# A change to a kernel

A Trainium2 kernel in raw Bass. Each change is traced through the code before it is run; then its result is given, and at the end why.

## The inputs

From the reference program:

~~~python
kernel_name = 'mk_macaron_d1_jaxref_r8_92c561'
_drawn_inputs = setup_inputs
def setup_inputs(seed: int=0):
    np.random.seed(seed)
    _w = jnp.asarray
    def _L0_attn_setup():
        import jax, jax.numpy as jnp
        import numpy as np
        B, L, D_INNER, N_STATE, DT_RANK = (2, 128, 256, 16, 64)
        key = jax.random.key(seed)
        k0, k1, k2, k3 = jax.random.split(key, 4)
        x = jax.random.normal(k0, (B, L, D_INNER), dtype=jnp.float32)
        W_x = jax.random.normal(k1, (DT_RANK + 2 * N_STATE, D_INNER), dtype=jnp.float32) * 0.02
        W_dt = jax.random.uniform(k2, (D_INNER, DT_RANK), minval=-0.1, maxval=0.1, dtype=jnp.float32)
        inv_dt_min = float(np.log(np.expm1(0.001)))
        inv_dt_max = float(np.log(np.expm1(0.1)))
        b_dt = jax.random.uniform(k3, (D_INNER,), minval=inv_dt_min, maxval=inv_dt_max, dtype=jnp.float32)
        A_log = jnp.log(jnp.broadcast_to(jnp.arange(1, N_STATE + 1, dtype=jnp.float32), (D_INNER, N_STATE)))
        D = jnp.ones((D_INNER,), dtype=jnp.float32)
        return {'x': x, 'W_x': W_x, 'W_dt': W_dt, 'b_dt': b_dt, 'A_log': A_log, 'D': D}
    _L0_attn_in = _L0_attn_setup()
    def _L0_ffn_setup():
        import jax, jax.numpy as jnp
        import numpy as np
        SEQ, BS, D, F, E = (128, 2, 256, 256, 8)
        key = jax.random.key(seed)
        ks = jax.random.split(key, 8)
        s = 0.02
        return {'hidden_states': jax.random.normal(ks[0], (SEQ, BS, D), jnp.float32), 'router_w': jax.random.normal(ks[1], (D, E), jnp.float32) * s, 'gate_w': jax.random.normal(ks[2], (E, D, F), jnp.float32) * s, 'up_w': jax.random.normal(ks[3], (E, D, F), jnp.float32) * s, 'down_w': jax.random.normal(ks[4], (E, F, D), jnp.float32) * s, 'shared_gate_w': jax.random.normal(ks[5], (D, F), jnp.float32) * s, 'shared_up_w': jax.random.normal(ks[6], (D, F), jnp.float32) * s, 'shared_down_w': jax.random.normal(ks[7], (F, D), jnp.float32) * s}
    _L0_ffn_in = _L0_ffn_setup()
    _d = {'L0_attn_x': _L0_attn_in['x'], 'L0_attn_W_x': _L0_attn_in['W_x'], 'L0_attn_W_dt': _L0_attn_in['W_dt'], 'L0_attn_b_dt': _L0_attn_in['b_dt'], 'L0_attn_A_log': _L0_attn_in['A_log'], 'L0_attn_D': _L0_attn_in['D'], 'L0_ffn_router_w': _L0_ffn_in['router_w'], 'L0_ffn_gate_w': _L0_ffn_in['gate_w'], 'L0_ffn_up_w': _L0_ffn_in['up_w'], 'L0_ffn_down_w': _L0_ffn_in['down_w'], 'L0_ffn_shared_gate_w': _L0_ffn_in['shared_gate_w'], 'L0_ffn_shared_up_w': _L0_ffn_in['shared_up_w'], 'L0_ffn_shared_down_w': _L0_ffn_in['shared_down_w']}
    _x0 = _d['L0_attn_x']
    _d['L0_attn_x'] = jax.random.normal(jax.random.fold_in(jax.random.key(seed), 1), (4, 512, 256), dtype=_x0.dtype)
    del _x0
    return _d
def setup_inputs(seed=0):
    import zlib
    import numpy as np
    out = dict(_drawn_inputs(seed))
    spreads = {'L0_attn_D': (1.0, 0.2)}
    factors = {'L0_attn_W_x': 4.722,
     'L0_attn_W_dt': 8.0,
     'L0_attn_b_dt': 7.197,
     'L0_attn_A_log': 6.79,
     'L0_ffn_router_w': 8.0,
     'L0_ffn_gate_w': 8.0,
     'L0_ffn_up_w': 8.0,
     'L0_ffn_down_w': 8.0,
     'L0_ffn_shared_gate_w': 4.54,
     'L0_ffn_shared_up_w': 4.483,
     'L0_ffn_shared_down_w': 4.482}
    for name, (base, spread) in spreads.items():
        noise = np.random.default_rng([zlib.crc32(name.encode()), seed]).standard_normal(out[name].shape)
        drawn = base * np.exp(spread * noise) if base else spread * noise
        out[name] = jnp.asarray(drawn.astype(out[name].dtype))
    for name, factor in factors.items():
        out[name] = (out[name] * factor).astype(out[name].dtype)
    return out
~~~

## The kernel

This version passes the check below. Parts that the changes do not touch are left out, as marked.

~~~python
from contextlib import ExitStack
import concourse.bass as bass
from concourse import mybir
ALU = mybir.AluOpType
ACT = mybir.ActivationFunctionType
AX = mybir.AxisListType
F32 = mybir.dt.float32
BF16 = mybir.dt.bfloat16
I32 = mybir.dt.int32
U32 = mybir.dt.uint32
P = 128
LN_EPS = 1e-5
def macaron_kernel(nc, x, w_xT, w_dtT, b_dt, a_log, d_skip, router_w, gate_w, up_w, down_w,
                   sh_gate_w, sh_up_w, sh_down_w, out):
    BATCH, L, D = x.shape
    E, _, F = gate_w.shape
    R = w_dtT.shape[0]
    N = a_log.shape[1]
    KC = D // P
    LT = L // P
    GT = BATCH * LT
    TOK = GT * P
# ... lines 23 to 25 left out
    SHARED = E
# ... lines 27 to 31 left out
    with ExitStack() as ctx:
        def sb(name, shape, dt=F32):
            return ctx.enter_context(nc.sbuf_tensor(name, shape, dt))
        def sem(name):
            return ctx.enter_context(nc.semaphore(name))
        x_sb = sb("x_sb", [P, GT, D])
        xn = sb("xn", [P, GT, D])
        xnT = sb("xnT", [P, KC, TOK])
        w_gu = sb("w_gu", [P, KC, E + 1, 2 * F])
        w_dn = sb("w_dn", [P, KC, E + 1, D])
        w_rt = sb("w_rt", [P, KC, E])
        w_x = sb("w_x", [P, KC, R + 3 * 2 * N])
        w_dt = sb("w_dt", [R, D])
        b_sb = sb("b_sb", [P, KC])
        d_sb = sb("d_sb", [P, KC])
# ... lines 47 to 49 left out
        dt_sb = sb("dt_sb", [P, KC, TOK])
        dtx = sb("dtx", [P, KC, TOK])
        bc_parts = sb("bc_parts", [96, TOK], BF16)
        ident = sb("ident", [P, P])
        before = sb("before", [P, P], BF16)
        ones = sb("ones", [P, P], BF16)
        pick = sb("pick", [96, 2 * N], BF16)
# ... lines 57 to 74 left out
        n_tiles = sb("n_tiles", [P, E])
        tiles_upto = sb("tiles_upto", [P, E])
        ones_e = sb("ones_e", [P, E])
        start_e = sb("start_e", [P, 2, E])
        slot_m = sb("slot_m", [P, 4, E, GT])
        slot_f = sb("slot_f", [P, GT])
        slot = sb("slot", [P, GT], U32)
        past = sb("past", [P, NR, E])
        expert_f = sb("expert_f", [P, NR])
        expert = sb("expert", [P, NR], I32)
        xg = sb("xg", [P, 4, D])
        tt = sb("tt", [P, 2, 4, P])
        th = sb("th", [P, 2, F])
        q_sb = sb("q_sb", [P, 2, F])
        h_sb = sb("h_sb", [P, 2, F])
        y_sb = sb("y_sb", [P, 4, D])
        da = sb("da", [P, 2, KC, L])
        dbx = sb("dbx", [P, 2, KC, L])
        hs = sb("hs", [P, 2, KC, L])
        gs = sb("gs", [P, 2, KC, L])
        c_sb = sb("c_sb", [P, 2, L])
# ... lines 96 to 114 stand in the diff
        router_in = sem("router_in")
        shared_in = sem("shared_in")
        experts_in = sem("experts_in")
        zeros_set = sem("zeros_set")
        zeros_out = sem("zeros_out")
        consts = sem("consts")
        pool_chain = sem("pool_chain")
        dve_chain = sem("dve_chain")
        ln_stats, ln_rstd, ln_xn, ln_tp, ln_xnT = (sem(f"ln_{s}") for s in ("stats", "rstd", "xn", "tp", "xnT"))
        rt_logits, rt_top, rt_exp, rt_onehot, rt_count, rt_read, rt_slot, rt_expert, rt_scaled, rt_scattered = (
            sem(f"rt_{s}") for s in ("logits", "top", "exp", "onehot", "count", "read", "slot", "expert", "scaled",
                                     "scattered"))
        sh_gu, sh_tanh, sh_mul, sh_hidden, sh_y, sh_x = (
            sem(f"sh_{s}") for s in ("gu", "tanh", "mul", "hidden", "y", "x"))
        ff_gu, ff_tanh, ff_mul, ff_hidden, ff_tp, ff_tpc, ff_y, ff_yc = (
            sem(f"ff_{s}") for s in ("gu", "tanh", "mul", "hidden", "tp", "tpc", "y", "yc"))
        ff_in = [sem(f"ff_in{u}") for u in range(4)]
        ff_out = [sem(f"ff_out{u}") for u in range(4)]
# ... lines 133 to 144 stand in the diff
        @block.sync
        def _(sp):
            def rows_of(b):
                return slice(b * LT, (b + 1) * LT)
            for b in range(BATCH):
                sp.dma_start(x_sb[:, rows_of(b), :], x_rows[:, rows_of(b), :]).then_inc(x_in[b], 16)
                if b == 0:
                    sp.dma_start(w_rt[:], router_w.rearrange("(k p) e -> p k e", p=P)).then_inc(router_in, 16)
            sp.dma_start(w_gu[:, :, SHARED, 0:F], sh_gate_w.rearrange("(k p) f -> p k f", p=P)).then_inc(shared_in, 16)
            sp.dma_start(w_gu[:, :, SHARED, F:], sh_up_w.rearrange("(k p) f -> p k f", p=P)).then_inc(shared_in, 16)
            sp.dma_start(w_dn[:, :, SHARED, :], sh_down_w.rearrange("(k p) f -> p k f", p=P)).then_inc(shared_in, 16)
            sp.wait_ge(zeros_set, 1)
            sp.dma_start(sorted_rows.rearrange("(j p) d -> p j d", p=P),
                         zero_row[:].unsqueeze(1).to_broadcast([P, NR, D])).then_inc(zeros_out, 16)
            for k in range(KC):
                for w, lo in ((gate_w, 0), (up_w, F)):
                    sp.dma_start(w_gu[:, k, 0:E, lo:lo + F],
                                 w[:, k * P:(k + 1) * P, :].rearrange("e p f -> p e f")).then_inc(experts_in, 16)
                sp.dma_start(w_dn[:, k, 0:E, :],
                             down_w[:, k * P:(k + 1) * P, :].rearrange("e p f -> p e f")).then_inc(experts_in, 16)
            sp.dma_start(w_x[:, :, 0:R], w_xT[:, 0:R].rearrange("(k p) r -> p k r", p=P)).then_inc(small_in, 16)
            for c in range(3):
                sp.dma_start(w_x[:, :, R + c * 2 * N:R + (c + 1) * 2 * N],
                             w_xT[:, R:].rearrange("(k p) r -> p k r", p=P)).then_inc(small_in, 16)
            sp.dma_start(w_dt[:], w_dtT).then_inc(small_in, 16)
            sp.dma_start(b_sb[:], b_dt).then_inc(small_in, 16)
            sp.dma_start(d_sb[:], d_skip).then_inc(small_in, 16)
# ... lines 172 to 198 left out
        def _(pool):
            chain = [0]
            def link(ins):
                chain[0] += 1
                ins.then_inc(pool_chain, 1)
                pool.wait_ge(pool_chain, chain[0])
# ... lines 205 to 232 left out
            def scatter(r):
# ... lines 234 to 236 left out
                for i in range(GT):
                    if i % LT == 0:
                        pool.wait_ge(rt_scaled, BATCH * r + i // LT + 1)
                    nc.gpsimd.indirect_dma_start(
                        out=sorted_rows, out_offset=bass.IndirectOffsetOnAxis(ap=slot[:, i:i + 1], axis=0),
                        in_=xn[:, i, :], in_offset=None).then_inc(rt_scattered, 16)
            def gather(r):
                for u in range(4):
                    pool.wait_ge(ff_out[u], 16 * uses(u) * (r + 1))
                for i in range(GT):
                    nc.gpsimd.indirect_dma_start(
                        out=xn[:, i, :], out_offset=None, in_=expert_out,
                        in_offset=bass.IndirectOffsetOnAxis(ap=slot[:, i:i + 1], axis=0)).then_inc(back_in[i], 16)
            def scan(b):
                def step(n0, i2=0):
                    s = N * b + n0 + i2
                    pool.wait_ge(sc_h, KC * s + KC)
                    pool.wait_ge(sc_cc, s + 1)
                    if not (b == 0 and n0 < 2):
                        pool.wait_ge(sc_tp, s - 1)
                    u = n0 % 2
# ... lines 258 to 269 stand in the diff
            gather(0)
            for b in range(BATCH):
                rstd_of(1, b)
            for b in range(BATCH):
                scan(b)
# ... lines 275 to 278 left out
        def _(act):
            def ln_copies(c, b):
                for q in range(2 * b, 2 * b + 2):
                    act.wait_ge(ln_tp, (GT // 2) * c + q + 1)
                    src = (T, Y)[q % 2][:, :].rearrange("p (i k t) -> p i k t", i=2, k=KC)
                    dst = xnT[:, :, 2 * q * P:(2 * q + 2) * P].rearrange("p k (i t) -> p i k t", i=2)
                    nc.scalar.activation(dst, src, ACT.Copy).then_inc(ln_xnT, 1)
            def shared(r):
                for u in range(2 * BATCH * r, 2 * BATCH * (r + 1)):
                    act.wait_ge(sh_gu, u + 1)
                    if u >= 2:
                        act.wait_ge(sh_mul, u - 1)
                    nc.scalar.activation(sh_th[:, u % 2], (H[0], T)[u % 2][:, :], ACT.Tanh, scale=0.5).then_inc(sh_tanh, 1)
            def routed(r):
                def tanh(j0, i4=0):
# ... lines 294 to 296 left out
                    nc.scalar.activation(th[:, j0 % 2], H[j0 % 2][:, 0:F], ACT.Tanh, scale=0.5).then_inc(ff_tanh, 1)
                def copy(j0, i4=0, lo=0, hi=4):
                    act.wait_ge(ff_tp, TS * r + j0 + 2 + i4)
                    nc.scalar.activation(tt[:, (j0 + 1) % 2, lo:hi], T[:, lo * P:hi * P].rearrange("p (a t) -> p a t", t=P),
                                         ACT.Copy).then_inc(ff_tpc, 1)
                copy(-1, lo=2)
                tanh(0)
                copy(0, lo=2)
                tanh(1)
                copy(1)
                with nc.Fori(0, NR - 6, 4, engines=[nc.scalar.engine]) as i4:
                    for j0 in range(2, 6):
                        tanh(j0, i4)
                        copy(j0, i4)
                tanh(NR - 1)
                copy(NR - 1, hi=2)
                copy(NR, hi=2)
# ... lines 314 to 334 stand in the diff
                    s = N * b + n0 + i2
                    u = n0 % 2
                    if not (b == 0 and n0 < 2):
                        act.wait_ge(sc_h, KC * (s - 1))
                    for k in range(KC):
                        nc.scalar.activation(da[:, u, k], dt_sb[:, k, lo:lo + L], ACT.Exp,
                                             scale=a_neg[:, k, bass.ds(n0 + i2, 1)]).then_inc(sc_da, 1)
# ... lines 342 to 354 stand in the diff
            shared(0)
            routed(0)
            act.wait_ge(a_log_in, 16)
# ... lines 358 to 367 stand in the diff
            for b in range(BATCH):
                ln_copies(2, b)
            route(1)
            shared(1)
            routed(1)
        @block.tensor
        def _(pe):
            def ln_transposes(c, b):
                for q in range(2 * b, 2 * b + 2):
                    pe.wait_ge(ln_xn, GT * c + 2 * q + 2)
                    if q >= 2:
                        pe.wait_ge(ln_xnT, (GT // 2) * c + q - 1)
                    dst = (T, Y)[q % 2]
                    for i in range(2):
                        for k in range(KC):
                            last = nc.tensor.transpose(dst[:, (i * KC + k) * P:(i * KC + k + 1) * P],
                                                       xn[:, 2 * q + i, k * P:(k + 1) * P], ident[:])
                    last.then_inc(ln_tp, 1)
            def route(r, b):
                c = 2 * r
                pe.wait_ge(ln_xnT, (GT // 2) * c + 2 * b + 2)
                for i in range(LT * b, LT * (b + 1)):
                    for k in range(KC):
                        last = nc.tensor.matmul(LG[:, i, :], xnT[:, k, i * P:(i + 1) * P], w_rt[:, k, :],
                                                start=(k == 0), stop=(k == KC - 1))
                last.then_inc(rt_logits, 1)
# ... lines 394 to 427 stand in the diff
                    pe.wait_ge(ff_tpc, TS * r + j0 + 1 + i4)
                    if j0 >= 2:
                        pe.wait_ge(ff_hidden, NR * r + j0 - 1 + i4)
                    for k in range(KC):
                        last = nc.tensor.matmul(H[j0 % 2][:, :], tt[:, j0 % 2, 2 + k], w_gu[:, k, bass.ds(e, 1), :].squeeze(1),
                                                start=(k == 0), stop=(k == KC - 1))
                    last.then_inc(ff_gu, 1)
                def turn(j0, i4=0):
                    if j0 >= 0:
                        pe.wait_ge(ff_tpc, TS * r + j0 + 1 + i4)
                    if j0 >= 1:
                        pe.wait_ge(ff_hidden, NR * r + j0 + i4)
                        for k in range(KC):
                            last = nc.tensor.transpose(T[:, k * P:(k + 1) * P], h_sb[:, (j0 - 1) % 2, k * P:(k + 1) * P], ident[:])
                    if j0 + 1 < NR:
                        u = (j0 + 1) % 4
                        pe.wait_ge(ff_in[u], 16 * (uses(u) * r + (j0 + 1) // 4 + 1) + 4 * i4)
                        for k in range(KC):
                            last = nc.tensor.transpose(T[:, (2 + k) * P:(3 + k) * P], xg[:, u, k * P:(k + 1) * P], ident[:])
                    last.then_inc(ff_tp, 1)
                def down(j0, i4=0):
                    e = pe.value_load(expert[0:1, bass.ds(j0 + i4, 1)], min_val=0, max_val=E - 1)
                    pe.wait_ge(ff_tpc, TS * r + j0 + 3 + i4)
                    pe.wait_ge(ff_yc, 1 + NR * r + j0 + i4)
                    for k in range(KC):
                        last = nc.tensor.matmul(Y[:, 0:D], tt[:, j0 % 2, k], w_dn[:, k, bass.ds(e, 1), :].squeeze(1),
                                                start=(k == 0), stop=(k == KC - 1))
                    last.then_inc(ff_y, 1)
# ... lines 456 to 459 left out
                pe.wait_ge(sh_x, GT * (r + 1))
                gate_up(0)
                turn(0)
                gate_up(1)
                turn(1)
                with nc.Fori(0, NR - 6, 4, engines=[nc.tensor.engine]) as i4:
                    for j0 in range(2, 6):
                        gate_up(j0, i4)
                        turn(j0, i4)
                        down(j0 - 2, i4)
                gate_up(NR - 1)
                turn(NR - 1)
                down(NR - 3)
# ... lines 473 to 502 stand in the diff
                        for i in range(LT):
# ... lines 504 to 523 stand in the diff
                    if b > 0 and c != 1:
                        route(c // 2, b - 1)
                if c != 1:
                    route(c // 2, BATCH - 1)
            pe.wait_ge(consts, 1)
            pe.wait_ge(router_in, 16)
            normalised(0)
            pe.wait_ge(shared_in, 16 * 3)
# ... lines 532 to 546 stand in the diff
            shared(1)
            routed(1)
        @block.vector
        def _(dve):
            chain = [0]
            def link(ins):
                chain[0] += 1
                ins.then_inc(dve_chain, 1)
                dve.wait_ge(dve_chain, chain[0])
            def stats_of(c, b):
                for i in range(LT * b, LT * (b + 1)):
                    last = nc.vector.bn_stats(stats[:, i], x_sb[:, i, :])
                link(last)
                for i in range(LT * b, LT * (b + 1)):
                    last = nc.vector.bn_aggr(mv[:, i], stats[:, i])
                last.then_inc(ln_stats, 1)
            def normalise(c, b):
                dve.wait_ge(ln_stats, BATCH * c + b + 1)
                dve.wait_ge(ln_rstd, BATCH * c + b + 1)
                for i in range(LT * b, LT * (b + 1)):
                    nc.vector.tensor_scalar(xn[:, i], x_sb[:, i, :], mv[:, i, 0:1], rstd[:, i:i + 1],
                                            ALU.subtract, ALU.mult).then_inc(ln_xn, 1)
            def route(r):
                dve.wait_ge(rt_logits, BATCH * (r + 1))
                nc.vector.tensor_reduce(top[:], LG, AX.X, ALU.max).then_inc(rt_top, 1)
# ... lines 572 to 579 left out
                flat = "p e i -> p (e i)"
# ... lines 581 to 585 left out
                nc.vector.tensor_tensor(slot_m[:, 1], slot_m[:, 0], RANK, ALU.add).then_inc(rt_read, 1)
# ... lines 587 to 595 left out
                link(nc.vector.tensor_scalar(score[:, 1], score[:, 0], 1.0, None, ALU.add))
                link(nc.vector.reciprocal(score[:, 2], score[:, 1]))
                dve.wait_ge(ln_tp, (GT // 2) * (2 * r + 1))
                for i in range(GT):
                    last = nc.vector.tensor_scalar(xn[:, i], xn[:, i], score[:, 2, i:i + 1], None, ALU.mult)
                    if i % LT == LT - 1:
                        last.then_inc(rt_scaled, 1)
                link(nc.vector.tensor_tensor(past[:], tiles_upto[:].unsqueeze(1).to_broadcast([P, NR, E]),
                                             tile_no[:].unsqueeze(2).to_broadcast([P, NR, E]), ALU.is_le))
                link(nc.vector.tensor_reduce(expert_f[:], past[:], AX.X, ALU.add))
                nc.vector.tensor_scalar(expert[:], expert_f[:], float(E - 1), None, ALU.min).then_inc(rt_expert, 1)
            def shared(r):
                for c2 in range(BATCH):
                    for fo in range(KC):
                        u = 2 * BATCH * r + 2 * c2 + fo
                        dve.wait_ge(sh_tanh, u + 1)
                        nc.vector.scalar_tensor_tensor(out=sh_q[:, fo], in0=sh_th[:, fo], scalar=1.0, in1=(H[0], T)[fo][:, :],
                                                       op0=ALU.add, op1=ALU.mult).then_inc(sh_mul, 1)
                        dve.wait_ge(sh_mul, u + 1)
                        nc.vector.tensor_tensor(sh_h[:, c2 % 2, fo], sh_q[:, fo], (H[1], Y)[fo][:, :], ALU.mult).then_inc(sh_hidden, 1)
# ... lines 616 to 622 stand in the diff
                    u = j0 % 2
                    dve.wait_ge(ff_tanh, NR * r + j0 + 1 + i4)
                    nc.vector.scalar_tensor_tensor(out=q_sb[:, u], in0=th[:, u], scalar=1.0, in1=H[u][:, 0:F],
                                                   op0=ALU.add, op1=ALU.mult).then_inc(ff_mul, 1)
# ... lines 627 to 629 left out
                    nc.vector.tensor_tensor(h_sb[:, u], q_sb[:, u], H[u][:, F:], ALU.mult).then_inc(ff_hidden, 1)
                def result(j0, i4=0):
# ... lines 632 to 635 left out
                    nc.vector.tensor_copy(y_sb[:, u], Y[:, 0:D]).then_inc(ff_yc, 1)
# ... lines 637 to 640 left out
                with nc.Fori(0, NR - 10, 4, engines=[nc.vector.engine]) as i4:
# ... lines 642 to 648 left out
            def combine(r, b):
                if b == 0:
                    dve.wait_ge(sh_x, GT * (r + 1))
                for i in range(LT * b, LT * (b + 1)):
# ... lines 653 to 690 stand in the diff
                    for k in range(KC):
                        dve.wait_ge(sc_dbx, s + 1)
                        if not (b == 0 and n0 < 2):
# ... lines 694 to 715 stand in the diff
                    rows = x_sb[:, b * LT:(b + 1) * LT, k * P:(k + 1) * P]
                    nc.vector.tensor_tensor(rows, rows, YA[k][:, :].rearrange("p (i d) -> p i d", i=LT), ALU.add).then_inc(sc_x, 1)
            nc.vector.memset(first[:], 0.0).then_inc(ff_yc, 1)
            dve.wait_ge(consts, 1)
            for b in range(BATCH):
                dve.wait_ge(x_in[b], 16)
                stats_of(0, b)
                if b > 0:
                    normalise(0, b - 1)
            normalise(0, BATCH - 1)
# ... lines 726 to 742 stand in the diff
            dve.wait_ge(sc_x, KC * BATCH)
            stats_of(2, BATCH - 1)
            normalise(2, BATCH - 1)
            route(1)
# ... lines 747 to 750 left out
_NAMES = ['x', 'W_x', 'W_dt', 'b_dt', 'A_log', 'D', 'router_w', 'gate_w', 'up_w', 'down_w',
# ... lines 752 to 773 left out
~~~

## The check

Each version is built for the chip and then run in the instruction-level simulator with its race detector on. The run must end, and the outputs must be finite and agree with the reference within bounds. A version can fail by a data race, a semaphore race, a deadlock, NaN or inf, wrong values, a read of memory that it has not written, or a refusal by the build. The simulator fills memory that was never written with NaN and refuses most reads of bytes that still belong to an earlier tile.

## Change 1, to the kernel above

~~~diff
--- before.py
+++ after.py
@@ -96,19 +96,21 @@
         sh_th = hs[:, 0]
         sh_q = hs[:, 1]
         sh_h = gs
-        rank_sb = c_sb[0:R, 0, :]
-        split_r = da[:, 0, 0, :]
-        sp_abs, sp_exp, sp_w, sp_ln = dbx[:, 0], dbx[:, 1], hs[:, 0], hs[:, 1]
-        sp_max, sp_tmp = gs[:, 0], gs[:, 1]
-        mid_part = c_sb[:, 1, :].bitcast(BF16)[:, 0:L]
+        sp_exp = xg[:].rearrange("p a d -> p (a d)").rearrange("p (k t) -> p k t", k=KC)
+        sp_ln = y_sb[:].rearrange("p a d -> p (a d)").rearrange("p (k t) -> p k t", k=KC)
+        rank_sb = tt[0:R, 0].rearrange("p a t -> p (a t)")
+        split_r = tt[:, 1].rearrange("p a t -> p (a t)")
+        mid_part = th[:].rearrange("p a f -> p (a f)").bitcast(BF16)[:, 0:L]
         bank = [ctx.enter_context(nc.psum_tensor(f"bank{i}", [P, 512], F32)) for i in range(8)]
         H = bank[0:2]
         T, Y = bank[2], bank[3]
-        PB, PC = bank[4], bank[5]
+        PB = (bank[4], H[0])
+        PC = (bank[5], H[1])
         YA = bank[6:8]
-        LG = H[0][:, 0:GT * E].rearrange("p (i e) -> p i e", e=E)
-        RANK = Y[:, 0:E * GT].rearrange("p (e i) -> p e i", e=E)
-        COUNT = Y[:, E * GT:2 * E * GT].rearrange("p (e i) -> p e i", e=E)
+        YS = bank[4:6]
+        LG = YA[0][:, 0:GT * E].rearrange("p (i e) -> p i e", e=E)
+        RANK = YA[1][:, 0:E * GT].rearrange("p (e i) -> p e i", e=E)
+        COUNT = YA[1][:, E * GT:2 * E * GT].rearrange("p (e i) -> p e i", e=E)
         x_in = [sem(f"x_in{b}") for b in range(BATCH)]
         small_in = sem("small_in")
         a_log_in = sem("a_log_in")
@@ -133,12 +135,14 @@
         back_in = [sem(f"back_in{i}") for i in range(GT)]
         back_x = sem("back_x")
         a_ready = sem("a_ready")
-        pj_bc, pj_hi, pj_split, pj_rank, pj_rankc, pj_z, pj_abs, pj_exp, pj_w, pj_ln, pj_max, pj_dt, pj_dtx, pj_xd = (
-            sem(f"pj_{s}") for s in ("bc", "hi", "split", "rank", "rankc", "z", "abs", "exp", "w", "ln", "max",
+        pj_bc, pj_hi, pj_split, pj_rank, pj_rankc, pj_z, pj_abs, pj_exp, pj_w, pj_tmp, pj_ln, pj_max, pj_dt, pj_dtx, pj_xd = (
+            sem(f"pj_{s}") for s in ("bc", "hi", "split", "rank", "rankc", "z", "abs", "exp", "w", "tmp", "ln", "max",
                                      "dt", "dtx", "xd"))
         sc_b, sc_c, sc_cc, sc_da, sc_dbx, sc_h, sc_g, sc_tp, sc_x = (
             sem(f"sc_{s}") for s in ("b", "c", "cc", "da", "dbx", "h", "g", "tp", "x"))
         done = sem("done")
+        def pj_banks(b):
+            return YA if b == 0 else (T, Y)
         block = ctx.enter_context(nc.Block())
         def uses(u):
             return len(range(u, NR, 4))
@@ -258,12 +262,17 @@
                     nc.gpsimd.tensor_tensor(gs[:, u], hs[:, u], c_sb[:, u].unsqueeze(1).to_broadcast([P, KC, L]),
                                             ALU.mult).then_inc(sc_g, 1)
                 step(0)
+                step(1)
+                with nc.Fori(0, 5, 2, engines=[nc.gpsimd.engine]) as i2:
+                    step(2, i2)
+                    step(3, i2)
                 if b > 0:
                     rstd_of(2, b - 1)
-                step(1)
-                with nc.Fori(0, N - 3, 2, engines=[nc.gpsimd.engine]) as i2:
-                    step(2, i2)
-                    step(3, i2)
+                with nc.Fori(0, 5, 2, engines=[nc.gpsimd.engine]) as i2:
+                    step(8, i2)
+                    step(9, i2)
+                step(14)
+                step(15)
             for b in range(BATCH):
                 rstd_of(0, b)
             scatter(0)
@@ -314,21 +323,23 @@
             def route(r):
                 act.wait_ge(rt_top, r + 1)
                 nc.scalar.activation(score[:, 0], top[:], ACT.Exp, scale=-1.0).then_inc(rt_exp, 1)
-            def project(b):
-                    ts = slice(b * L, (b + 1) * L)
-                    act.wait_ge(pj_bc, b + 1)
-                    nc.scalar.activation(bc_parts[:, ts], T[0:96, :], ACT.Copy).then_inc(pj_hi, 1)
-                    act.wait_ge(pj_rank, b + 1)
-                    nc.scalar.activation(rank_sb, H[0][0:R, :], ACT.Copy).then_inc(pj_rankc, 1)
-                    for k in range(KC):
-                        act.wait_ge(pj_z, KC * b + k + 1)
-                        if b > 0 and k == 0:
-                            act.wait_ge(pj_dt, KC * b)
-                        nc.scalar.activation(sp_abs[:, k], (H[1], Y)[k][:, :], ACT.Abs, bias=b_sb[:, k:k + 1]).then_inc(pj_abs, 1)
-                    act.wait_ge(pj_abs, KC * (b + 1))
-                    nc.scalar.activation(sp_exp, sp_abs, ACT.Exp, scale=-1.0).then_inc(pj_exp, 1)
-                    act.wait_ge(pj_w, b + 1)
-                    nc.scalar.activation(sp_ln, sp_w, ACT.Ln).then_inc(pj_ln, 1)
+            def project_bc(b):
+                ts = slice(b * L, (b + 1) * L)
+                act.wait_ge(pj_bc, b + 1)
+                nc.scalar.activation(bc_parts[:, ts], pj_banks(b)[0][0:96, :], ACT.Copy).then_inc(pj_hi, 1)
+                act.wait_ge(pj_rank, b + 1)
+                nc.scalar.activation(rank_sb, pj_banks(b)[1][0:R, :], ACT.Copy).then_inc(pj_rankc, 1)
+            def project_exp(b):
+                for k in range(KC):
+                    act.wait_ge(pj_z, KC * b + k + 1)
+                    if b > 0:
+                        act.wait_ge(pj_dt, b)
+                    nc.scalar.activation(sp_exp[:, k], pj_banks(b)[k][:, :], ACT.Abs, bias=b_sb[:, k:k + 1]).then_inc(pj_abs, 1)
+                act.wait_ge(pj_abs, KC * (b + 1))
+                nc.scalar.activation(sp_exp, sp_exp, ACT.Exp, scale=-1.0).then_inc(pj_exp, 1)
+            def project_ln(b):
+                act.wait_ge(pj_tmp, b + 1)
+                nc.scalar.activation(sp_ln, sp_ln, ACT.Ln).then_inc(pj_ln, 1)
             def scan(b):
                 lo = b * L
                 def step(n0, i2=0):
@@ -342,13 +353,27 @@
                     act.wait_ge(sc_c, s + 1)
                     if not (b == 0 and n0 < 2):
                         act.wait_ge(sc_g, s - 1)
-                    nc.scalar.activation(c_sb[:, u], PC[:, :], ACT.Copy).then_inc(sc_cc, 1)
-                act.wait_ge(pj_dt, KC * BATCH)
+                    nc.scalar.activation(c_sb[:, u], PC[u][:, :], ACT.Copy).then_inc(sc_cc, 1)
+                act.wait_ge(pj_dt, b + 1)
                 step(0)
                 step(1)
-                with nc.Fori(0, N - 3, 2, engines=[nc.scalar.engine]) as i2:
+                with nc.Fori(0, 3, 2, engines=[nc.scalar.engine]) as i2:
                     step(2, i2)
                     step(3, i2)
+                if b + 1 < BATCH:
+                    project_bc(b + 1)
+                with nc.Fori(0, 3, 2, engines=[nc.scalar.engine]) as i2:
+                    step(6, i2)
+                    step(7, i2)
+                if b + 1 < BATCH:
+                    project_exp(b + 1)
+                with nc.Fori(0, 3, 2, engines=[nc.scalar.engine]) as i2:
+                    step(10, i2)
+                    step(11, i2)
+                step(14)
+                if b + 1 < BATCH:
+                    project_ln(b + 1)
+                step(15)
             for b in range(BATCH):
                 ln_copies(0, b)
             route(0)
@@ -358,10 +383,13 @@
             nc.scalar.activation(a_exp[:], a_in[:], ACT.Exp).then_inc(a_ready, 1)
             act.wait_ge(a_ready, 1)
             nc.scalar.activation(a_neg[:], a_exp[:], ACT.Copy, scale=-1.0).then_inc(a_ready, 1)
-            for b in range(BATCH):
-                ln_copies(1, b)
-            for b in range(BATCH):
-                project(b)
+            ln_copies(1, 0)
+            project_bc(0)
+            ln_copies(1, 1)
+            project_exp(0)
+            ln_copies(1, 2)
+            project_ln(0)
+            ln_copies(1, 3)
             act.wait_ge(a_ready, 2)
             for b in range(BATCH):
                 scan(b)
@@ -394,34 +422,34 @@
             def count(r):
                 pe.wait_ge(rt_onehot, r + 1)
                 flat = onehot[:].rearrange("p e i -> p (e i)")
-                nc.tensor.matmul(Y[:, 0:E * GT], before[:], flat, start=True, stop=True)
-                nc.tensor.matmul(Y[:, E * GT:2 * E * GT], ones[:], flat, start=True, stop=True).then_inc(rt_count, 1)
+                nc.tensor.matmul(YA[1][:, 0:E * GT], before[:], flat, start=True, stop=True)
+                nc.tensor.matmul(YA[1][:, E * GT:2 * E * GT], ones[:], flat, start=True, stop=True).then_inc(rt_count, 1)
             def shared(r):
-                for c2 in range(BATCH):
-                    rhs = [xnT[:, k, c2 * L:(c2 + 1) * L] for k in range(KC)]
-                    for fo in range(KC):
-                        u = 2 * BATCH * r + 2 * c2 + fo
-                        if fo == 0 and c2 == 0:
-                            pe.wait_ge(rt_onehot, r + 1)
-                        if fo == 0 and c2 > 0:
-                            pe.wait_ge(sh_x, GT * r + LT * c2)
-                        if fo == 1 and c2 == 0:
-                            pe.wait_ge(rt_read, r + 1)
-                        for w, dst in ((0, (H[0], T)[fo]), (F, (H[1], Y)[fo])):
-                            for k in range(KC):
-                                last = nc.tensor.matmul(dst[:, :], w_gu[:, k, SHARED, w + fo * P:w + (fo + 1) * P], rhs[k],
-                                                        start=(k == 0), stop=(k == KC - 1))
-                        last.then_inc(sh_gu, 1)
-                        if c2 == 0 and fo == 0:
-                            count(r)
-                    pe.wait_ge(sh_hidden, 2 * BATCH * r + 2 * c2 + 2)
-                    for q in range(LT):
+                def gate_up(b, fo):
+                    if b > 0:
+                        pe.wait_ge(sh_hidden, 2 * (BATCH * r + b - 1) + fo + 1)
+                    for w, dst in ((0, (H[0], T)[fo]), (F, (H[1], Y)[fo])):
+                        for k in range(KC):
+                            last = nc.tensor.matmul(dst[:, :], w_gu[:, k, SHARED, w + fo * P:w + (fo + 1) * P],
+                                                    xnT[:, k, b * L:(b + 1) * L], start=(k == 0), stop=(k == KC - 1))
+                    last.then_inc(sh_gu, 1)
+                def down(b):
+                    pe.wait_ge(sh_hidden, 2 * (BATCH * r + b + 1))
+                    for q in range(LT * b, LT * (b + 1)):
                         if q >= 2:
-                            pe.wait_ge(sh_x, GT * r + LT * c2 + q - 1)
+                            pe.wait_ge(sh_x, GT * r + q - 1)
                         for k in range(KC):
-                            last = nc.tensor.matmul(H[q % 2][:, 0:D], sh_h[:, c2 % 2, k, q * P:(q + 1) * P], w_dn[:, k, SHARED, :],
-                                                    start=(k == 0), stop=(k == KC - 1))
+                            last = nc.tensor.matmul(YS[q % 2][:, 0:D], sh_h[:, b % 2, k, (q % LT) * P:(q % LT + 1) * P],
+                                                    w_dn[:, k, SHARED, :], start=(k == 0), stop=(k == KC - 1))
                         last.then_inc(sh_y, 1)
+                for b in range(BATCH):
+                    gate_up(b, 0)
+                    if b == 0:
+                        count(r)
+                    gate_up(b, 1)
+                    if b > 0:
+                        down(b - 1)
+                down(BATCH - 1)
             def routed(r):
                 def gate_up(j0, i4=0):
                     e = pe.value_load(expert[0:1, bass.ds(j0 + i4, 1)], min_val=0, max_val=E - 1)
@@ -473,30 +501,40 @@
                 turn(NR)
                 down(NR - 2)
                 down(NR - 1)
-            def project(b):
+            def project_bc(b):
                 lo = b * L
                 pe.wait_ge(ln_xnT, GT // 2 + 2 * b + 2)
-                if b > 0:
-                    pe.wait_ge(pj_split, b)
+                if b == 1:
+                    pe.wait_ge(ln_xnT, GT)
+                if b > 1:
                     pe.wait_ge(pj_max, KC * b)
                 for k in range(KC):
-                    last = nc.tensor.matmul(T[0:96, :], w_x[:, k, R:], xnT[:, k, lo:lo + L], start=(k == 0), stop=(k == KC - 1))
+                    last = nc.tensor.matmul(pj_banks(b)[0][0:96, :], w_x[:, k, R:], xnT[:, k, lo:lo + L], start=(k == 0), stop=(k == KC - 1))
                 last.then_inc(pj_bc, 1)
+            def project_rank(b):
+                lo = b * L
                 for k in range(KC):
-                    last = nc.tensor.matmul(H[0][0:R, :], w_x[:, k, 0:R], xnT[:, k, lo:lo + L], start=(k == 0), stop=(k == KC - 1))
+                    last = nc.tensor.matmul(pj_banks(b)[1][0:R, :], w_x[:, k, 0:R], xnT[:, k, lo:lo + L], start=(k == 0), stop=(k == KC - 1))
                 last.then_inc(pj_rank, 1)
+            def project_z(b):
                 pe.wait_ge(pj_rankc, b + 1)
+                pe.wait_ge(pj_split, b + 1)
                 for k in range(KC):
-                    nc.tensor.matmul((H[1], Y)[k][:, :], w_dt[:, k * P:(k + 1) * P], rank_sb, start=True, stop=True).then_inc(pj_z, 1)
+                    nc.tensor.matmul(pj_banks(b)[k][:, :], w_dt[:, k * P:(k + 1) * P], rank_sb, start=True, stop=True).then_inc(pj_z, 1)
+            def spread(b, n0, i2=0):
+                s = N * b + n0 + i2
+                u = n0 % 2
+                if n0 + N * b == 0:
+                    pe.wait_ge(pj_split, 1)
+                if n0 == 0 and b > 0:
+                    pe.wait_ge(pj_split, b + 1)
+                for dst, m, used, signal in ((PB[u], 0, sc_dbx, sc_b), (PC[u], N, sc_cc, sc_c)):
+                    if not (b == 0 and n0 < 2):
+                        pe.wait_ge(used, s - 1)
+                    nc.tensor.matmul(dst[:, :], pick[:, bass.ds(m + n0 + i2, 1)].to_broadcast([96, P]),
+                                     bc_parts[:, b * L:(b + 1) * L], start=True, stop=True).then_inc(signal, 1)
             def scan(b):
                 lo = b * L
-                def spread(n0, i2=0):
-                    s = N * b + n0 + i2
-                    for dst, m, used, signal in ((PB, 0, sc_dbx, sc_b), (PC, N, sc_cc, sc_c)):
-                        if not (b == 0 and n0 == 0):
-                            pe.wait_ge(used, s)
-                        nc.tensor.matmul(dst[:, :], pick[:, bass.ds(m + n0 + i2, 1)].to_broadcast([96, P]), bc_parts[:, lo:lo + L],
-                                         start=True, stop=True).then_inc(signal, 1)
                 def add(n0, i2=0):
                     pe.wait_ge(sc_g, N * b + n0 + 1 + i2)
                     for k in range(KC):
@@ -504,20 +542,32 @@
                             last = nc.tensor.matmul(YA[k][:, i * P:(i + 1) * P], gs[:, n0 % 2, k, i * P:(i + 1) * P], ident[:],
                                                     start=False, stop=(n0 == N - 1), is_transpose=True, skip_group_check=True)
                     last.then_inc(sc_tp, 1)
-                spread(0)
-                spread(1)
+                def rounds(n0, count):
+                    with nc.Fori(0, count - 1, 2, engines=[nc.tensor.engine]) as i2:
+                        for u in range(2):
+                            add(n0 + u, i2)
+                            spread(b, n0 + u + 3, i2)
                 if b > 0:
                     pe.wait_ge(sc_x, KC * b)
+                pe.wait_ge(pj_xd, b + 1)
                 for k in range(KC):
                     for i in range(LT):
                         nc.tensor.matmul(YA[k][:, i * P:(i + 1) * P], xnT[:, k, lo + i * P:lo + (i + 1) * P], ident[:],
                                          start=(i == 0), stop=False, is_transpose=True, skip_group_check=True)
-                with nc.Fori(0, N - 3, 2, engines=[nc.tensor.engine]) as i2:
-                    for u in range(2):
-                        spread(2 + u, i2)
-                        add(u, i2)
-                add(N - 2)
-                add(N - 1)
+                rounds(0, 4)
+                if b + 1 < BATCH:
+                    project_bc(b + 1)
+                    project_rank(b + 1)
+                rounds(4, 4)
+                if b + 1 < BATCH:
+                    project_z(b + 1)
+                rounds(8, 4)
+                add(12)
+                spread(b, 15)
+                for u in range(3):
+                    add(13 + u)
+                    if b + 1 < BATCH:
+                        spread(b + 1, u)
             def normalised(c):
                 for b in range(BATCH):
                     ln_transposes(c, b)
@@ -532,15 +582,17 @@
             shared(0)
             routed(0)
             pe.wait_ge(ff_yc, 1 + NR)
-            normalised(1)
             pe.wait_ge(small_in, 16 * 7)
-            pe.wait_ge(ln_xnT, GT)
-            for b in range(BATCH):
-                project(b)
-            pe.wait_ge(pj_split, BATCH)
-            pe.wait_ge(pj_max, KC * BATCH)
-            pe.wait_ge(pj_xd, BATCH)
+            ln_transposes(1, 0)
+            project_bc(0)
+            project_rank(0)
+            ln_transposes(1, 1)
+            project_z(0)
+            for b in range(2, BATCH):
+                ln_transposes(1, b)
             pe.wait_ge(consts, 2)
+            for n in range(3):
+                spread(0, n)
             for b in range(BATCH):
                 scan(b)
             normalised(2)
@@ -616,7 +668,7 @@
                     for q in range(LT):
                         i = LT * c2 + q
                         dve.wait_ge(sh_y, GT * r + i + 1)
-                        nc.vector.scalar_tensor_tensor(out=x_sb[:, i], in0=H[q % 2][:, 0:D], scalar=0.25, in1=x_sb[:, i],
+                        nc.vector.scalar_tensor_tensor(out=x_sb[:, i], in0=YS[q % 2][:, 0:D], scalar=0.25, in1=x_sb[:, i],
                                                        op0=ALU.mult, op1=ALU.add).then_inc(sh_x, 1)
             def routed(r):
                 def hidden(j0, i4=0):
@@ -653,38 +705,42 @@
                     dve.wait_ge(back_in[i], 16 * (r + 1))
                     nc.vector.scalar_tensor_tensor(out=x_sb[:, i], in0=xn[:, i], scalar=0.25, in1=x_sb[:, i],
                                                    op0=ALU.mult, op1=ALU.add).then_inc(back_x, 1)
-            def project(b):
-                    ts = slice(b * L, (b + 1) * L)
-                    dve.wait_ge(pj_hi, b + 1)
-                    link(nc.vector.tensor_tensor(split_r[0:96], T[0:96, :], bc_parts[:, ts], ALU.subtract))
-                    nc.vector.tensor_copy(bc_parts[32:64, ts], split_r[32:64])
-                    link(nc.vector.tensor_copy(mid_part[64:96], split_r[64:96]))
-                    nc.vector.tensor_tensor(bc_parts[64:96, ts], split_r[64:96], mid_part[64:96], ALU.subtract).then_inc(pj_split, 1)
-                    dve.wait_ge(pj_exp, b + 1)
-                    nc.vector.tensor_scalar(sp_w, sp_exp, 1.0, None, ALU.add).then_inc(pj_w, 1)
-                    for k in range(KC):
-                        nc.vector.tensor_scalar(sp_max[:, k], (H[1], Y)[k][:, :], b_sb[:, k:k + 1], 0.0, ALU.add, ALU.max).then_inc(pj_max, 1)
-                    dve.wait_ge(pj_w, b + 1)
-                    link(nc.vector.scalar_tensor_tensor(out=sp_tmp, in0=sp_w, scalar=-1.0, in1=sp_exp, op0=ALU.add, op1=ALU.subtract))
-                    dve.wait_ge(pj_max, KC * (b + 1))
-                    link(nc.vector.tensor_tensor(sp_tmp, sp_max, sp_tmp, ALU.subtract))
-                    dve.wait_ge(pj_ln, b + 1)
-                    nc.vector.tensor_tensor(dt_sb[:, :, ts], sp_ln, sp_tmp, ALU.add).then_inc(pj_dt, KC)
-                    dve.wait_ge(pj_dt, KC * (b + 1))
-                    nc.vector.tensor_tensor(dtx[:, :, ts], dt_sb[:, :, ts], xnT[:, :, ts], ALU.mult).then_inc(pj_dtx, 1)
-                    dve.wait_ge(pj_dtx, b + 1)
-                    for k in range(KC):
-                        last = nc.vector.tensor_scalar(xnT[:, k, ts], xnT[:, k, ts], d_sb[:, k:k + 1], None, ALU.mult)
-                    last.then_inc(pj_xd, 1)
+            def project_split(b):
+                ts = slice(b * L, (b + 1) * L)
+                dve.wait_ge(pj_hi, b + 1)
+                link(nc.vector.tensor_tensor(split_r[0:96], pj_banks(b)[0][0:96, :], bc_parts[:, ts], ALU.subtract))
+                nc.vector.tensor_copy(bc_parts[32:64, ts], split_r[32:64])
+                link(nc.vector.tensor_copy(mid_part[64:96], split_r[64:96]))
+                nc.vector.tensor_tensor(bc_parts[64:96, ts], split_r[64:96], mid_part[64:96], ALU.subtract).then_inc(pj_split, 1)
+            def project_w(b):
+                ts = slice(b * L, (b + 1) * L)
+                dve.wait_ge(pj_exp, b + 1)
+                nc.vector.tensor_scalar(sp_ln, sp_exp, 1.0, None, ALU.add).then_inc(pj_w, 1)
+                for k in range(KC):
+                    nc.vector.tensor_scalar(dt_sb[:, k, ts], pj_banks(b)[k][:, :], b_sb[:, k:k + 1], 0.0, ALU.add, ALU.max).then_inc(pj_max, 1)
+                dve.wait_ge(pj_w, b + 1)
+                nc.vector.scalar_tensor_tensor(out=sp_exp, in0=sp_ln, scalar=-1.0, in1=sp_exp, op0=ALU.add, op1=ALU.subtract).then_inc(pj_tmp, 1)
+                dve.wait_ge(pj_max, KC * (b + 1))
+                dve.wait_ge(pj_tmp, b + 1)
+                link(nc.vector.tensor_tensor(dt_sb[:, :, ts], dt_sb[:, :, ts], sp_exp, ALU.subtract))
+            def project_dt(b):
+                ts = slice(b * L, (b + 1) * L)
+                dve.wait_ge(pj_ln, b + 1)
+                nc.vector.tensor_tensor(dt_sb[:, :, ts], dt_sb[:, :, ts], sp_ln, ALU.add).then_inc(pj_dt, 1)
+                dve.wait_ge(pj_dt, b + 1)
+                nc.vector.tensor_tensor(dtx[:, :, ts], dt_sb[:, :, ts], xnT[:, :, ts], ALU.mult).then_inc(pj_dtx, 1)
+                dve.wait_ge(pj_dtx, b + 1)
+                for k in range(KC):
+                    last = nc.vector.tensor_scalar(xnT[:, k, ts], xnT[:, k, ts], d_sb[:, k:k + 1], None, ALU.mult)
+                last.then_inc(pj_xd, 1)
+            def product(b, n0, i2=0):
+                s = N * b + n0 + i2
+                dve.wait_ge(sc_b, s + 1)
+                if not (b == 0 and n0 < 2):
+                    dve.wait_ge(sc_h, KC * (s - 1))
+                nc.vector.tensor_tensor(dbx[:, n0 % 2], dtx[:, :, b * L:(b + 1) * L],
+                                        PB[n0 % 2][:, :].unsqueeze(1).to_broadcast([P, KC, L]), ALU.mult).then_inc(sc_dbx, 1)
             def scan(b):
-                lo = b * L
-                def product(n0, i2=0):
-                    s = N * b + n0 + i2
-                    dve.wait_ge(sc_b, s + 1)
-                    if not (b == 0 and n0 < 2):
-                        dve.wait_ge(sc_h, KC * (s - 1))
-                    nc.vector.tensor_tensor(dbx[:, n0 % 2], dtx[:, :, lo:lo + L],
-                                            PB[:, :].unsqueeze(1).to_broadcast([P, KC, L]), ALU.mult).then_inc(sc_dbx, 1)
                 def states(n0, i2=0):
                     s = N * b + n0 + i2
                     u = n0 % 2
@@ -694,22 +750,34 @@
                             dve.wait_ge(sc_g, s - 1)
                         dve.wait_ge(sc_da, KC * s + k + 1)
                         nc.vector.tensor_tensor_scan(hs[:, u, k], da[:, u, k], dbx[:, u, k], 0.0, ALU.mult, ALU.add).then_inc(sc_h, 1)
-                        if k == 0 and n0 < N - 1:
-                            product(n0 + 1, i2)
-                product(0)
+                        if k == 0:
+                            if n0 < N - 1:
+                                product(b, n0 + 1, i2)
+                            elif b + 1 < BATCH:
+                                product(b + 1, 0)
+                def pairs(n0, count):
+                    with nc.Fori(0, count - 1, 2, engines=[nc.vector.engine]) as i2:
+                        states(n0, i2)
+                        states(n0 + 1, i2)
                 states(0)
+                states(1)
                 if b > 0:
                     add_y(b - 1)
                     dve.wait_ge(sc_x, KC * b)
                     stats_of(2, b - 1)
-                states(1)
-                with nc.Fori(0, N - 5, 2, engines=[nc.vector.engine]) as i2:
-                    states(2, i2)
-                    states(3, i2)
+                pairs(2, 6)
+                if b + 1 < BATCH:
+                    project_split(b + 1)
+                pairs(8, 2)
                 if b > 0:
                     normalise(2, b - 1)
-                states(N - 2)
-                states(N - 1)
+                pairs(10, 4)
+                if b + 1 < BATCH:
+                    project_w(b + 1)
+                states(14)
+                if b + 1 < BATCH:
+                    project_dt(b + 1)
+                states(15)
             def add_y(b):
                 dve.wait_ge(sc_tp, N * (b + 1))
                 for k in range(KC):
@@ -726,17 +794,20 @@
             route(0)
             shared(0)
             routed(0)
+            dve.wait_ge(small_in, 16 * 7)
             for b in range(BATCH):
                 combine(0, b)
                 dve.wait_ge(back_x, LT * (b + 1))
                 stats_of(1, b)
                 if b > 0:
                     normalise(1, b - 1)
+                if b == 2:
+                    project_split(0)
+                if b == 3:
+                    project_w(0)
             normalise(1, BATCH - 1)
-            dve.wait_ge(small_in, 16 * 7)
-            for b in range(BATCH):
-                project(b)
-            dve.wait_ge(pj_dtx, BATCH)
+            project_dt(0)
+            product(0, 0)
             for b in range(BATCH):
                 scan(b)
             add_y(BATCH - 1)
~~~

### Trace

1. The hunks, in order.
- Aliases: `sp_exp` is now `xg`, `sp_ln` is `y_sb`, and `rank_sb` and `split_r` are halves of `tt`. `mid_part` is `th`. `PB=(bank4,H0)`, `PC=(bank5,H1)` and `YS=bank4,5`. `LG` moves from H[0] to YA[0]; `RANK` and `COUNT` move from Y to YA[1].
- Semaphores: `pj_tmp` is new, and `pj_dt` counts 1 per batch. `pj_banks(b)` is YA for b=0, else (T, Y).
- Pool: the scan loop is cut at step 8, with `rstd_of(2,b-1)` there.
- Activation: `project` is split into bc/exp/ln and placed inside the scans.
- PE: `count` goes to YA[1] and `shared` is pipelined. `project` is split, `spread` runs three ahead, and there is a `rounds` helper.
- Vector: `YS` is used in shared, `project` is split four ways, and `product` crosses the batch border.

2. Shapes. BATCH=4, L=512, KC=2, N=16, LT=4, GT=16. `xg` and `y_sb` hold 4*256=1024 floats, which is 2*512. `tt[:,0]` holds 512. `th` holds 512 floats, so 1024 bf16, of which 512 are taken. All fit. No SBUF tensor is added.

3. Do the new aliases hit late readers? `y_sb` is read by the expert output DMAs. `project_w(0)` follows `combine`, which waits on `back_in`; the gather that feeds it first waits `ff_out[u]`. `xg` and `tt` were read by PE, and Activation writes them only after `pj_z` or `pj_rank` from PE. `th` was read by the Vector engine itself, which has waited `ff_mul` behind each of those reads by then. Closed.

4. In-place arithmetic. `sp_ln = sp_exp+1` (`pj_w`), then `sp_exp = (sp_ln-1)-sp_exp` (`pj_tmp`). Ln overwrites `sp_ln` only after `pj_tmp`, so the read of `sp_ln` is finished. `dt_sb` gets max, minus tmp, plus ln: the old sum, with `pj_max` and a link between. The next Abs waits `pj_dt >= b`. Values hold.

5. Projection banks. For b=0, z overwrites YA[0] after `pj_split` 1 and YA[1] after `pj_rankc` 1. Scan(0) writes YA after `pj_xd` 1. For b=1, T/Y wait for `ln_xnT` 16, all copies of c=1. For b=2, the wait is `pj_max` 4, and max follows `pj_exp`, hence Abs. Ordered.

6. Shared. `gate_up(1,0)` waits `sh_hidden` 1 and `gate_up(1,1)` waits 2, so both banks of a pair have been read. `gate_up(0,1)` writes T/Y; the preceding `route(r,3)` waited for every `ln_xnT` of that round. `down(b)` puts q in YS[q%2] after `sh_x` q-1. `sh_h[:,0]` for c2=2 is rewritten only after the Vector engine has waited all `sh_y` of c2=0. Fine.

7. Spread counts. Spreads 0,1,2 come first. `rounds(0,4)` does adds 0..3 and spreads 3..6; `rounds(4,4)` does 4..7 and 7..10; `rounds(8,4)` does 8..11 and 11..14. Then come add 12, spread 15, and adds 13..15 with next-batch spreads 0..2. Slot s reuses slot s-2 and waits `used >= s-1`, which covers product s-2 and copy s-2. In the middle trip s=7 waits 6. At the border s=18 waits 17, which is `product(b+1,0)`.

8. Could the interleave deadlock? Activation `project_bc(b+1)`, after step 5, needs PE adds 0..3 and spreads to 6: available. Vector `project_split`, after states 7 and product 8, needs spread 8; that sits in `rounds(4,4)`, before `project_z`. Activation `project_exp`, after step 9, needs z, after spread 10. Vector `project_w`, after states 13, needs `pj_exp`. Activation `project_ln`, after step 14, needs `pj_tmp`, available then; Vector `project_dt`, after states 14, needs `pj_ln`. At the border PE waits `sc_x` in scan(b+1) after spreads 0..2, and the Vector engine reaches `add_y(b)` after states 0 and 1, which need nothing from PE after these. Pool step 1 needs `sc_tp` 16(b+1), posted by add 15. Pool `rstd_of(2,b-1)` needs stats issued after states 1, and `normalise(2,b-1)` comes after states 9. No cycle.

9. First projection. PE does ln(1,0), bc, rank, ln(1,1), z. Vector splits at b==2, after `normalise(1,1)`, and runs `project_w(0)` at b==3, after `normalise(1,2)`. Activation has matching order. This closes, and `product(0,0)` follows `pj_dtx` 1.

10. The moved `LG`. In round 1 YA[0] has no earlier user. In round 2, the last user before `route(1,b)` is the scan output: the Vector engine runs `add_y(3)`, which waits `sc_tp >= 64` and reads `YA[k][:, :]`, posting `sc_x`. Does PE wait for that read before writing LG? After scan(3), PE goes straight to `normalised(2)`. The `sc_x` wait exists only inside scan, `if b > 0: pe.wait_ge(sc_x, KC * b)`, so its greatest value is 6; `add_y(3)` brings it to 8.

11. Other paths that might order it. `ln_transposes(2,0)` and `(2,1)` wait `ln_xn` up to 32+8=40, met by `normalise(2,0)` and `normalise(2,1)`, issued in scans 1 and 2. `ln_xnT` 17 and 18 come from `ln_copies(2,0)`, whose only wait is `ln_tp` from PE. Then `route(1,0)` waits `ln_xnT >= 18` and writes `LG[:, 0..3, :]`, YA[0] columns 0..31. `route(1,1)` follows `ln_transposes(2,2)`, which needs `ln_xn` 48: `normalise(2,2)`, issued in scan(3) before `add_y(3)`. Only `ln_transposes(2,3)` needs `normalise(2,3)`, which follows `sc_x` 8. So `route(1,0)` and `route(1,1)` have no order against `add_y(3)`'s read of YA[0].

12. Before the change LG was in H[0], apart from YA, so no `sc_x` wait was needed there. Now the bytes overlap, and it is the same bank and quadrants. The Trainium skill's PSUM page says a TensorE write and a VectorE read on one bank and quadrant collide unless guarded, and asks for semaphore guarding by bank. By duration the read may well finish first, since two rounds of transposes and Activation copies precede `route(1,0)`; that is luck of timing, not an order.

13. `count(1)` in YA[1] waits `rt_onehot` 2, set by Vector `route(1)` after `add_y(3)`. That one is ordered.

14. Weighing: arithmetic, capacity and progress hold. The one open place is `route(1,0)` and `route(1,1)` on PE writing YA[0] against `add_y(3)` reading it. No printed wait joins them, so a detector that works from ordering should report it. The residual chance of passing is that only actual overlap in time is flagged. The forecast is a data race.

Verdict before the run: it fails with a data race (chance of passing: 17 in 100).

### Result

The version failed with a data race.

~~~text
PsumBankConflict: PSUM bank conflict (core 0): PE WRITE(bank6) and the earlier DVE READ(bank6) both use PSUM bank 6, partitions 0-31, and nothing orders them: the earlier instruction is DVE instruction #539 and engine PE is only synchronized with DVE instructions through #538.
Prior Instruction I-5520 : DVE TensorTensor wait:S[sc_tp]>=64 out=[dt.float32@x_sb_set+3072:[[4096, 128], [256, 4], [1, 128]]] in=[dt.float32@x_sb_set+3072:[[4096, 128], [256, 4], [1, 128]], dt.float32@bank6_set:[[512, 128], [1, 512]]] op=AluOpType.add  update:S[sc_x]++1
Current Instruction I-3667 :  PE Matmult wait:S[ln_xnT]>=18 out=[dt.float32@bank6_set:[[512, 128], [1, 8]]] in=[dt.float32@w_rt_set:[[16, 128], [1, 8]], dt.float32@xnT_set:[[4096, 128], [1, 128]]] start_tensor_calc=True stop_tensor_calc=False tile_size=(128, 128) tile_position=(0, 0) 
~~~

## Trying a fix

Steps 10 and 11 name this fault. The PE write of bank6 waiting `ln_xnT` 18 is `route(1,0)` into `LG`; DVE #539, waiting `sc_tp` 64, is `add_y(3)`'s read. PE knows DVE only through #538. The repair must supply `sc_x` 8 before `normalised(2)`, also covering YA[1].

~~~diff
--- before.py
+++ after.py
@@ -596,4 +596,5 @@
             for b in range(BATCH):
                 scan(b)
+            pe.wait_ge(sc_x, KC * BATCH)
             normalised(2)
             shared(1)
~~~

With KC 2 and BATCH 4, `sc_x` 8 is the last count that `add_y(3)` posts, so both YA reads end before PE writes LG. `add_y(3)` needs only `sc_tp` 64, posted earlier by PE, so no cycle arises. The run stopped at the second routing; the second `shared` and `routed` rounds may still hide a fault, but their reused banks and tiles trace as ordered, in part through `sc_g`, `sh_x` and `pj_split`. Chance of passing: 88 in 100.

The patched version passed the check.

The pass confirms that `sc_x` 8 orders `add_y(3)` before LG; it was not run on a chip. The patch cures the fault with more order than needed: "must supply `sc_x` 8 before `normalised(2)`" is false. `route(1,0)` and `route(1,1)` need it, and 7 covers bank6. It gives up overlap of the first round-2 transposes with `add_y(3)`. A wait inside PE `route`, for r 1 and b 0, would keep it. The try's claim that the reused banks and tiles of the second rounds are ordered rests in part on routed code that is left out.

## Why change 1 failed

The deciding rule is the one on the Trainium skill's PSUM page: order accesses by bank and quadrant. The hardware does not arbitrate; an overlap raises an error and spoils reads, so a run on the chip could end with an error or wrong values. Whether the two accesses overlap in time there: not run. Before the change a separate bank, `H[0]`, protected `LG` from the scan's last read.

The trace in hindsight. The forecast of the version's failure was right, by the right cause; steps 10 and 11 decided it.

Step 11 is false in "needs `ln_xn` 48": q reaches 5, so the wait is 32+2*5+2=44, which `normalise(2,2)` supplies. Its conclusion stands.

Step 1 is false in "`project` is split four ways": the Vector engine's `project` becomes three functions, `project_split`, `project_w` and `project_dt`. Nothing later rests on the count.

Step 3 is false in "`xg` and `tt` were read by PE, and Activation writes them only after `pj_z` or `pj_rank` from PE": the half `tt[:, 1]` is `split_r`, written by the Vector engine after `pj_hi`, itself behind `pj_bc` from PE.

The result settles the doubt in step 14: missing order alone is reported. Step 12's remark on durations was a guess. Step 3 leaned partly on routed code only partly printed. The patched version's pass bears out that the later rounds hid no second fault that the check finds.

To carry over. When a PSUM alias moves to another bank in a phased kernel, list that bank's last reader before each reuse, including the final loop iteration whose wait existed only inside the next iteration, and find the wait on the writing engine that covers it, directly or through a chain over other engines.
